# A change to a kernel

A Trainium2 kernel in raw Bass. Each change is traced through the code before it is run; then its result is given, and at the end why.

## The inputs

From the reference program:

~~~python
kernel_name = 'mk_gnn_ffn_d1_gnn_r8_162dd4'
~~~

The reference program's inputs, by name, type and shape:

~~~text
x: float32 [1250, 768]
src: int32 [21250]
dst: int32 [21250]
L0_gnn_W1: float32 [768, 2048]
L0_gnn_att_src1: float32 [4, 512]
L0_gnn_att_dst1: float32 [4, 512]
L0_gnn_b1: float32 [2048]
L0_gnn_W2: float32 [2048, 768]
L0_gnn_att_src2: float32 [1, 768]
L0_gnn_att_dst2: float32 [1, 768]
L0_gnn_b2: float32 [768]
L0_ffn_Wr: float32 [768, 8]
L0_ffn_w1: float32 [8, 768, 384]
L0_ffn_w3: float32 [8, 768, 384]
L0_ffn_w2: float32 [8, 384, 768]
L0_ffn_s1: float32 [768, 384]
L0_ffn_s3: float32 [768, 384]
L0_ffn_s2: float32 [384, 768]
~~~

## The kernel

This version passes the check below. Parts that the changes do not touch are left out, as marked.

~~~python
from contextlib import ExitStack
import numpy as np
import concourse.bass as bass
from concourse import mybir
ALU = mybir.AluOpType
ACT = mybir.ActivationFunctionType
AX = mybir.AxisListType
F32 = mybir.dt.float32
F16 = mybir.dt.float16
BF16 = mybir.dt.bfloat16
I32 = mybir.dt.int32
U32 = mybir.dt.uint32
# ... lines 13 to 18 left out
def build(nc, x, src, dst, W1, as1, ad1, b1, W2, as2, ad2, b2, Wr, w1, w3, w2, s1, s3, s2, out):
    N, D = x.shape
    NE = src.shape[0]
    H, C = as1.shape
    E, _, INNER = w1.shape
    T = 125
    NT = N // T
    KD = D // 128
    CH = C // 128
    NCH = H * CH
# ... lines 29 to 42 left out
    NB = len(DB)
    NG = NB * (CH + 1)
# ... lines 45 to 103 left out
    H1O = [at(o + 8000 * b, [128, 2, 4, CH, T], F16) for b in range(2)]; o += 16000
# ... lines 105 to 115 left out
    HT = [at(o, [128, 2, NCH, T], F16) for o in (o_t, o_h1, o_h1 + 8000, o_y)]
# ... lines 117 to 165 left out
    b1c = small([128, NCH], F32)
    V2F = small([128, NCH, 2], F32)
    V2S = small([128, NCH, 2, 2], F16)
# ... lines 169 to 218 left out
    H1D = dram("h1_d", [NT, 128, 2, NCH, T], F16)
# ... lines 220 to 222 left out
    with ctx:
# ... lines 224 to 318 left out
        s_x2h = sem("x2T_hi")
        s_x2lo = sem("x2T_lo")
        s_wrl = sem("router_loaded")
        s_lg = sem("logits_done")
        s_lgm = sem("logits_shifted")
        s_pe = sem("probs_exp")
        s_wg = [sem(f"ffn_weights_loaded{q}") for q in range(3)]
        s_wgh = sem("ffn_weights_hi")
        s_wgl = sem("ffn_weights_lo")
        s_gdn = sem("gate_done")
        s_udn = sem("up_done")
        s_sg = sem("silu_made")
        s_gx = sem("gate_times_up")
        s_ah = sem("act_hi")
        s_alo = sem("act_lo")
        s_s3 = sem("scores_split")
        s_s3t = sem("scores_transposed")
        s_s3c = sem("scores_rows_made")
        s_sd3 = sem("shared_down_done")
        s_sdc = sem("shared_copied")
        s_sdr = sem("shared_added")
        s_rr = sem("rank_rows_done")
        s_rk = sem("rank_rows_used")
        s_ind = sem("slots_onehot_made")
        s_tk = sem("token_table_done")
        s_tok = sem("token_table_made")
        s_xg = [sem(f"rows_gathered{b}") for b in range(XGN)]
        s_xgt = sem("rows_transposed")
        s_xgh = sem("rows_hi")
        s_xgl = sem("rows_lo")
        s_ed = sem("expert_down_done")
        s_yo = sem("expert_rows_made")
        s_tkf = sem("slot_numbers_made")
        s_wsl = sem("slot_weights_made")
        s_ysc = [sem(f"expert_rows_added_to_out{b}") for b in range(4)]
        s_fin = sem("x2_and_shared_stored")
        block = ctx.enter_context(nc.Block())
        def w1_use(h, k):
            return KD * (h - 1) + k
        def w1_in(h, k):
            if h == 0:
                return W1F[:, k, :], s_wst[0], 16
            u = w1_use(h, k)
            return WST[:, u % 2, 0:C], s_wst[u % 2], 16 * (u // 2 + 1 + (1 - u % 2))
        def step(h, b, i):
            return NT * (NB * h + b) + i
        def ht_use(j):
            return (HT[0], s_ht[0], 16) if j == 0 else (HT[1 + (j - 1) % 3], s_ht[1 + (j - 1) % 3], 16 * (1 + (j - 1) // 3))
        def max_row(h):
            return ROWM[:, :] if 0 < h < H else ROW[:, 0, :]
        def bank2(j):
            return (0, 2, 6)[j % 3]
# ... lines 371 to 391 stand in the diff
        def ffn_weights(n):
            if n == 0:
                return s1, s3, s2
            return w1[n - 1], w3[n - 1], w2[n - 1]
        @block.sync
        def _(sp):
            sp.dma_start(ED[:, 0], src.rearrange("(a q p) -> q a p", a=2, p=T)).then_inc(s_edges, 16)
            sp.dma_start(ED[:, 1], dst.rearrange("(a q p) -> q a p", a=2, p=T)).then_inc(s_edges, 16)
            for n, (a, b) in enumerate(PIECES):
                for r in ROWS:
                    sp.dma_start(XA[r, a:b, :], x[T * a:T * b, :].rearrange("(i p) d -> p i d", p=T)[r]
                                 ).then_inc(s_x[n], 16)
            sp.dma_start(W1F[:, :, :], W1[:, 0:C].rearrange("(k p) c -> p k c", p=128)).then_inc(s_wst[0], 16)
            with nc.allow_non_contiguous_dma(reason="one small column load"):
                sp.dma_start(b1c[:, :], b1.rearrange("(c p) -> p c", p=128)).then_inc(s_bias, 16)
            def load_w(u, view):
                sp.wait_ge(s_wl, KD + max(u - 1, 0))
                sp.dma_start(WST[:, u % 2, :], view).then_inc(s_wst[u % 2], 16)
            def load_w1(h):
                load_al(h)
                load_w1_rows(h, range(KD))
            def load_al(h):
                if h:
                    sp.wait_ge(s_hl, NT * h)
                for r in ROWS:
                    n = r.stop - r.start
                    sp.dma_start(AR1[r, 0, :], as1[h:h + 1, :].to_broadcast([n, C])).then_inc(s_arep, 16)
                    sp.dma_start(AR1[r, 1, :], ad1[h:h + 1, :].to_broadcast([n, C])).then_inc(s_arep, 16)
            def load_w1_rows(h, ks):
                for k in ks:
                    load_w(w1_use(h, k), W1[128 * k:128 * k + 128, C * h:C * h + C])
            def store_xt(i):
                sp.wait_ge(s_xtl, i + 1)
                sp.dma_start(XTD[i], XTR[:, i % 3].rearrange("p a k n -> p (a k n)")).then_inc(s_xts[i % 3], 16)
            def slot_uses(v):
                return 16 * (v // 3 + 1)
            def load_xt(h, i):
                v = NT + NT * h + i
                if v - 3 < NT:
                    sp.wait_ge(s_xts[v % 3], slot_uses(v - 3))
                else:
                    sp.wait_ge(s_proj, v - 3 - NT + 1)
                if h == 0:
                    sp.wait_ge(s_xts[i % 3], slot_uses(i))
                sp.dma_start(XTR[:, v % 3].rearrange("p a k n -> p (a k n)"), XTD[i]).then_inc(s_xts[v % 3], 16)
            def load_v2(ch):
                if ch >= 3:
                    sp.wait_ge(s_vp, 2 * (ch - 2))
                sp.dma_start(WV[ch % 3][:, :], W2[128 * ch:128 * ch + 128, :]).then_inc(s_w2g[ch % 3], 16)
            load_al(0)
            sp.dma_start(A2R[:, 0, :], as2.to_broadcast([128, D])).then_inc(s_a2v, 16)
# ... lines 443 to 450 left out
            for ch in range(3 + NT, NCH):
# ... lines 452 to 465 left out
            def load_masks(h, t):
                u = (NT // 2) * (h - 1) + t
                if u < 2:
                    sp.wait_ge(s_mu, NT)
                else:
                    sp.wait_ge(s_mu, NT * (1 + (u - 2) // (NT // 2)) + 2 * ((u - 2) % (NT // 2)) + 2)
                for r in ROWS:
                    sp.dma_start(MSKL[u % 2][r, :, :],
                                 MSKD[2 * t:2 * t + 2].rearrange("j p n -> p j n")[r]).then_inc(s_ml[u % 2], 16)
            def chain_shift(h):
                sp.wait_ge(s_aac, h + 1)
                sp.dma_start(AAD[h], TR[:, :]).then_inc(s_aad, 16)
                sp.wait_ge(s_aad, 16 * (h + 1))
                if h:
                    sp.wait_ge(s_p1, NT * NB * h)
                    sp.wait_ge(s_p2, NT * NB * h)
                for r in ROWS:
                    sp.dma_start(ROW[r, :, :].rearrange("p a n -> p (a n)"),
                                 AAD[h:h + 1].rearrange("o a n -> o (a n)").to_broadcast([r.stop - r.start, 2 * N])
                                 ).then_inc(s_rows, 16)
            def store_h1(k):
                h, b = divmod(k, NB)
                j0, nj = TB[b].start, len(TB[b])
                sp.wait_ge(s_y6, CH * (k + 1))
                for part in range(2):
                    sp.dma_start(H1D[j0:j0 + nj, :, part, CH * h:CH * h + CH, :].rearrange("j p c n -> p j (c n)"),
                                 H1O[k % 2][:, part, 0:nj, :, :].rearrange("p j c n -> p j (c n)")
                                 ).then_inc(s_h1s[k % 2], 16)
            load_w1(1)
            sp.wait_ge(s_vp, 2 * NCH)
            chain_row(0)
            for i in range(3):
                load_xt(1, i)
            for j in range(NT):
                sp.wait_ge(s_mm, j + 1)
                for r in ROWS:
                    sp.dma_start(MSKD[j, r], MSK[r, j % 2, :]).then_inc(s_ms[j % 2], 16)
            for i in range(3, 6):
                load_xt(1, i)
            chain_shift(0)
            for i in range(6, NT):
                load_xt(1, i)
            for b in range(2):
                sp.wait_ge(s_ms[b], 32 * (NT // 2))
            def load_w2(ch):
                if ch == 0:
                    sp.wait_ge(s_mu, NT * H)
                if ch >= 3:
                    sp.wait_ge(s_w2l, ch - 2)
                u = NCH + ch
                sp.dma_start(W2G[u % 3][:, :], W2[128 * ch:128 * ch + 128, :]).then_inc(s_w2g[u % 3], 16)
            for h in range(H):
                if h + 1 < H:
                    if h:
                        store_h1(NB * h - 1)
                        for i in range(3, NT):
                            load_xt(h + 1, i)
# ... lines 523 to 533 stand in the diff
                        load_w1_rows(h + 2, range(2, KD))
                    chain_shift(h + 1)
                    if h + 2 < H:
                        for t in range(2):
                            load_masks(h + 2, t)
                    else:
# ... lines 540 to 561 stand in the diff
                if j == 0:
                    sp.wait_ge(s_h1s[(NB * H - 3) % 2], 32 * ((NB * H - 3) // 2 + 1))
                    sp.wait_ge(s_h1s[(NB * H - 4) % 2], 32 * ((NB * H - 4) // 2 + 1))
                    sp.wait_ge(s_p6, NT * NB * H)
                elif j == 1:
                    sp.wait_ge(s_a2, NB * H - 1)
                    sp.wait_ge(s_h1s[(NB * H - 2) % 2], 32 * ((NB * H - 2) // 2 + 1))
                elif j == 2:
                    sp.wait_ge(s_a2, NB * H)
                    sp.wait_ge(s_h1s[(NB * H - 1) % 2], 32 * ((NB * H - 1) // 2 + 1))
                elif j >= 4:
                    sp.wait_ge(s_pj2, j - 2)
                sp.dma_start(place[:, :, :, :].rearrange("p a c n -> p (a c n)"),
                             H1D[j].rearrange("p a c n -> p (a c n)")).then_inc(arrived, 16)
            load_ht(0)
            store_h1(NB * H - 2)
            load_ht(1)
            sp.wait_ge(s_w2l, NCH)
            for t in range(2):
                load_masks(H, t)
            store_h1(NB * H - 1)
            chain_row(H)
            load_ht(2)
            load_ht(3)
            for t in range(2, 5):
                load_masks(H, t)
            load_ht(4)
            chain_shift(H)
            for j in range(5, NT):
                load_ht(j)
            sp.wait_ge(s_pj2, NT)
            for r in ROWS:
                sp.dma_start(B2R[r, :], b2.rearrange("(o d) -> o d", o=1).to_broadcast([r.stop - r.start, D])
                             ).then_inc(s_bias, 16)
            for j in range(NT):
                for r in ROWS:
                    sp.dma_start(X2[r, j, :], x[T * j:T * j + T, :][r]).then_inc(s_xr[j], 16)
            sp.wait_ge(s_p4, NT * NB * (H + 1))
            def weight_part(n, q):
                w = ffn_weights(n)[q]
                place = WG0 if n == 0 and q < 2 else WG
                sp.dma_start(place[:, HALF * q:HALF * q + HALF].rearrange("p (k i) -> p k i", i=w.shape[1]),
                             w.rearrange("(k p) i -> p k i", p=128)).then_inc(s_wg[q], 16)
            weight_part(0, 0)
            weight_part(0, 1)
            def store_xn(i):
                sp.wait_ge(s_xn2, i + 1)
                for r in ROWS:
                    sp.dma_start(XND[T * i:T * i + T, :][r], XN2[r, i % 2, :]).then_inc(s_xns[i % 2], 16)
            for i in range(NT - 1):
                store_xn(i)
            sp.wait_ge(s_at2, NT)
# ... lines 614 to 631 left out
        def _(pool):
# ... lines 633 to 656 left out
            for ch in range(NCH):
# ... lines 658 to 739 left out
        def _(act):
# ... lines 741 to 751 left out
            def h_hi(h, i):
                act.wait_ge(s_proj, NT * h + i + 1)
                if h >= 2 and i == 0:
                    act.wait_ge(s_att, NG * (h - 1))
                A(HB[h % 2][:, i, 0, :], PS[0:T, 6 + i % 2, :], ACT.Copy, scale=1.0 / SW).then_inc(s_hh, 1)
# ... lines 757 to 770 left out
            for i in range(NT):
                h_hi(0, i)
                while k * NT < 2 * NCH * (i + 1):
# ... lines 774 to 797 left out
            def p_hi(h, b, i):
# ... lines 799 to 803 left out
                elif h:
                    act.wait_ge(s_att, NG * (h - 1) + (CH + 1) * (b + 1))
                if q == 0:
                    act.wait_ge(s_ctok, 1)
                A(P[:, i, 0, lo:lo + n], TMP[:, q % NTMP, 0:n], ACT.Copy).then_inc(s_p5, 1)
            p_made = [0] * (H + 1)
            def p_steps(h, n):
                for u in range(p_made[h], min(p_made[h] + n, NT * NB + 2)):
                    if u == 0:
                        p_branch(h, 0, 0)
                    if u + 1 < NT * NB:
                        p_branch(h, *divmod(u + 1, NT))
                    if u < NT * NB:
                        p_exp(h, *divmod(u, NT))
                    if 1 <= u <= NT * NB:
                        p_hi(h, *divmod(u - 1, NT))
                p_made[h] = min(p_made[h] + n, NT * NB + 2)
            def y_step(h, b, c):
                g = CH * h + c
                y = CH * (NB * h + b) + c
                n = DB[b][1]
                act.wait_ge(s_y1, y + 1)
                if y >= 1:
                    act.wait_ge(s_y3, y)
                if y == 0:
                    act.wait_ge(s_bias, 16)
                A(RB[:, 0:n], YB[:, y % 3, 0:n], ACT.Relu, bias=b1c[:, g:g + 1], scale=1.0 / SX
                  ).then_inc(s_yr, 1)
                A(YB[:, y % 3, 0:n], YB[:, y % 3, 0:n], ACT.Exp, bias=b1c[:, g:g + 1], scale=1.0 / SX
                  ).then_inc(s_y2, 1)
            def y_hi(h, b, c):
                k = NB * h + b
                y = CH * k + c
                n, nj = DB[b][1], len(TB[b])
                act.wait_ge(s_y3, y + 1)
                if c == 0 and k >= 2:
                    act.wait_ge(s_h1s[k % 2], 32 * (k // 2))
                    act.wait_ge(s_a2, k - 1)
                A(H1O[k % 2][:, 0, 0:nj, c, :], YB[:, y % 3, 0:n].rearrange("p (j n) -> p j n", n=T), ACT.Copy, scale=SX
                  ).then_inc(s_y5, 1)
            def w2_hi(ch):
                if ch == 9:
                    act.wait_ge(s_att, NG * (H - 1))
                u = NCH + ch
                act.wait_ge(s_w2g[u % 3], 16 * (u // 3 + 1))
                A(W2S[ch][:, 0, :], W2G[u % 3][:, :], ACT.Copy, scale=SW).then_inc(s_w2h, 1)
            for j in range(NT):
                act.wait_ge(s_mt, j + 1)
                if j >= 2:
                    act.wait_ge(s_ms[j % 2], 32 * (j // 2))
                    act.wait_ge(s_mu, j - 1)
                A(MSK[:, j % 2, :].rearrange("p (a i n) -> p a i n", a=2, n=T), blocks16(PH, T, 2 * (j % 3)),
                  ACT.Relu, bias=1.0, scale=-1.0).then_inc(s_act, 1)
                act.wait_ge(s_act, j + 1)
                A(MSK[:, j % 2, :], MSK[:, j % 2, :], ACT.Copy, scale=NEG).then_inc(s_mm, 1)
# ... lines 859 to 870 stand in the diff
                    if c >= 0:
                        y_step(h, b, c)
                    p_steps(h, cur // 2)
                    if h + 1 < H:
                        p_steps(h + 1, NEXT_STEPS[g] // 2)
                    if c >= 0:
                        y_hi(h, b, c)
                    p_steps(h, cur - cur // 2)
                    if h + 1 < H:
                        p_steps(h + 1, NEXT_STEPS[g] - NEXT_STEPS[g] // 2)
                    if h + 2 < H and g in W1_AT:
# ... lines 882 to 887 stand in the diff
                b = bank2(j)
                A(H2[j][:, 0, 0:D].rearrange("p (a n) -> p a n", a=2), PS[0:T, b:b + 2, 0:DH], ACT.Copy,
                  scale=1.0 / SW).then_inc(s_h2h, 1)
            act.wait_ge(s_wrl, 16)
            A(WRS[:, :, 0, :], WRG[:, :, :], ACT.Copy, scale=SW).then_inc(s_wh, 1)
            for j in range(NT):
                p_steps(H, P2_STEPS[j])
                h2_hi(j)
            assert p_made[H] == NT * NB + 2
            def x2t_hi(i):
                act.wait_ge(s_x2t, i + 1)
                b = 2 * (i % 2)
                A(X2T[:, 0, :, T * i:T * i + T].rearrange("p (a k) n -> p a k n", a=2),
                  PS[:, b:b + 2, 0:375].rearrange("p a (k n) -> p a k n", n=T), ACT.Copy).then_inc(s_x2h, 1)
            for j in range(NT):
                act.wait_ge(s_var, len(PIECES) + 1 + j)
                A(SD[:, j:j + 1], MV[:, j, 1:2], ACT.Sqrt).then_inc(s_sd, 1)
                if j:
                    x2t_hi(j - 1)
            def ffn_hi(n, q):
                act.wait_ge(s_wg[q], 16 * (n + 1))
                if n == 0:
                    act.wait_ge(s_at2, NT)
                if n >= 2 and q == 0:
                    if n == 2:
                        act.wait_ge(s_sd3, NT)
                    else:
                        act.wait_ge(s_ed, 4 * (n - 2))
                A(WS[n % 2][:, 0, HALF * q:HALF * q + HALF], (WG0 if n == 0 and q < 2 else WG)[:, HALF * q:HALF * q + HALF], ACT.Copy,
                  scale=SW).then_inc(s_wgh, 1)
            ffn_hi(0, 0)
            x2t_hi(NT - 1)
            ffn_hi(0, 1)
            ffn_hi(0, 2)
            act.wait_ge(s_lgm, 1)
            A(LG[:, :, :], LG[:, :, :], ACT.Exp).then_inc(s_pe, 1)
            def silu(n, w):
                act.wait_ge(s_gdn, n + 1)
                if n >= 2:
                    act.wait_ge(s_alo, n - 1)
                A(SG[:, n % 2, 0:w], PS[:, 6, 0:w], ACT.Silu, scale=1.0 / (SX * SW)).then_inc(s_sg, 1)
            def act_hi(n, dst_, w):
                act.wait_ge(s_gx, n + 1)
                A(dst_, SG[:, n % 2, 0:w], ACT.Copy).then_inc(s_ah, 1)
            for n in range(9):
                lo, w = BLK[n % 3]
                silu(n, w)
                act_hi(n, AB[:, 0, n // 3, lo:lo + w], w)
                if 1 <= n <= 3:
                    ffn_hi(1, n - 1)
            for j in range(NT):
                act.wait_ge(s_sd3, j + 1)
# ... lines 940 to 983 left out
        def _(dve):
# ... lines 985 to 1032 left out
            def h_lo(h, i):
                q = NT * h + i
                if i == 0:
                    dve.wait_ge(s_arep, 64 * (h + 1))
                dve.wait_ge(s_hh, q + 1)
                for a in range(2):
                    V.tensor_tensor_reduce(HB[h % 2][:, i, 1, :], PS[0:T, 6 + i % 2, :], AR1[:, a, :],
                                           1.0 / (SX * SW), 0.0, ALU.mult, ALU.add, AL[:, a, h, i:i + 1]
                                           ).then_inc(s_dve, 1)
                    made[0] += 1
                    dve.wait_ge(s_dve, made[0])
                V.scalar_tensor_tensor(HB[h % 2][:, i, 1, :], PS[0:T, 6 + i % 2, :], 1.0 / SW,
                                       HB[h % 2][:, i, 0, :], ALU.mult, ALU.subtract).then_inc(s_hl, 1)
# ... lines 1046 to 1054 left out
            for i in range(NT):
# ... lines 1056 to 1059 left out
                h_lo(0, i)
# ... lines 1061 to 1102 left out
            dve.wait_ge(s_va, 2 * NCH)
# ... lines 1104 to 1151 left out
            def p_steps(h, n):
                for u in range(p_made[h], min(p_made[h] + n, NT * NB + 2)):
                    if u < NT * NB:
                        p_leaky(h, *divmod(u, NT))
                    if 1 <= u <= NT * NB:
                        p_count(h, *divmod(u - 1, NT))
                    if 2 <= u:
                        p_lo(h, *divmod(u - 2, NT))
                p_made[h] = min(p_made[h] + n, NT * NB + 2)
            for j in range(NT):
                chain_max(0, j)
                if j % 3 == 2:
                    h_lo(1, j // 3)
            chain_shift(0)
            chain_shift_rows(0)
            def den_read(h, b):
                a = NG * h + (CH + 1) * b
                n = DB[b][1]
                dve.wait_ge(s_att, a + 1)
                V.reciprocal(RDEN[:, 0:n], PS[:, a % 4, 0:n]).then_inc(s_rd, 1)
            def att_read(h, b, c):
                a = NG * h + (CH + 1) * b + c + 1
                y = CH * (NB * h + b) + c
                n = DB[b][1]
                if c == 0:
                    dve.wait_ge(s_rd, NB * h + b + 1)
                dve.wait_ge(s_att, a + 1)
                if y >= 3:
                    dve.wait_ge(s_y6, y - 2)
                V.tensor_tensor(YB[:, y % 3, 0:n], PS[:, a % 4, 0:n], RDEN[:, 0:n], ALU.mult).then_inc(s_y1, 1)
            def y_elu(h, b, c):
                y = CH * (NB * h + b) + c
                n = DB[b][1]
                dve.wait_ge(s_y2, y + 1)
                V.scalar_tensor_tensor(YB[:, y % 3, 0:n], YB[:, y % 3, 0:n], -1.0, RB[:, 0:n], ALU.add,
                                       ALU.min).then_inc(s_y3, 1)
            def h1_lo(h, b, c):
                k = NB * h + b
                y = CH * k + c
                n, nj = DB[b][1], len(TB[b])
                dve.wait_ge(s_y5, y + 1)
                V.scalar_tensor_tensor(H1O[k % 2][:, 1, 0:nj, c, :], YB[:, y % 3, 0:n].rearrange("p (j n) -> p j n", n=T),
                                       SX, H1O[k % 2][:, 0, 0:nj, c, :], ALU.mult, ALU.subtract).then_inc(s_y6, 1)
            def a2_add(k):
                j0, nj = TB[k % NB].start, len(TB[k % NB])
                dve.wait_ge(s_a2, k + 1)
                if k:
                    dve.wait_ge(s_a2r, k)
                V.tensor_tensor(A2C[:, 2 * j0:2 * j0 + 2 * nj], A2C[:, 2 * j0:2 * j0 + 2 * nj], PS[0:T, 4, 0:2 * nj], ALU.add
                                ).then_inc(s_a2r, 1)
            def w2_lo(ch):
                dve.wait_ge(s_w2h, ch + 1)
# ... lines 1204 to 1215 stand in the diff
                    cur = CUR_STEPS[h][g]
                    if c < 0:
                        den_read(h, b)
                    else:
                        att_read(h, b, c)
                    if h + 1 < H and g == ROW_AT:
                        chain_row(h + 1)
                    if h + 1 < H and g == SHIFT_AT:
                        chain_shift_rows(h + 1)
                    p_steps(h, cur // 2)
                    if h + 1 < H:
                        p_steps(h + 1, NEXT_STEPS[g] // 2)
                    if c >= 0:
                        y_elu(h, b, c)
                    if c == 1 and NB * h + b:
                        a2_add(NB * h + b - 1)
                    if h + 1 < H and MAX_STEPS[g]:
                        for j in range(maxed, maxed + MAX_STEPS[g]):
                            chain_max(h + 1, j)
                        maxed += MAX_STEPS[g]
                        if maxed == NT:
                            chain_shift(h + 1)
                    p_steps(h, cur - cur // 2)
                    if h + 1 < H:
                        p_steps(h + 1, NEXT_STEPS[g] - NEXT_STEPS[g] // 2)
                    if c >= 0:
                        h1_lo(h, b, c)
                    if h + 2 < H and g in W1_AT:
# ... lines 1244 to 1249 stand in the diff
            V.tensor_scalar(AL[:, 1, H, :], A2C[:, 1:2 * NT:2], 1.0 / (SX * SW), None, ALU.mult).then_inc(s_a2r, 1)
            dve.wait_ge(s_a2r, NB * H + 1)
            chain_row(H)
            def h2_lo(j):
                dve.wait_ge(s_h2h, j + 1)
                b = bank2(j)
                V.memset(H2[j][:, 0, D:D + 1], 1.0).then_inc(s_h2l, 1)
                V.memset(H2[j][:, 1, D:D + 1], 0.0).then_inc(s_h2l, 1)
                V.scalar_tensor_tensor(H2[j][:, 1, 0:D].rearrange("p (a n) -> p a n", a=2),
                                       PS[0:T, b:b + 2, 0:DH], 1.0 / SW,
                                       H2[j][:, 0, 0:D].rearrange("p (a n) -> p a n", a=2), ALU.mult,
                                       ALU.subtract).then_inc(s_h2l, 1)
            dve.wait_ge(s_wh, KD * H + 1)
            V.scalar_tensor_tensor(WRS[:, :, 1, :], WRG[:, :, :], SW, WRS[:, :, 0, :], ALU.mult, ALU.subtract
                                   ).then_inc(s_wl, 1)
            h2_lo(0)
            for j in range(NT):
                chain_max(H, j)
            chain_shift(H)
            h2_lo(1)
            chain_shift_rows(H)
            for j in range(2, NT):
                p_steps(H, P2_STEPS[j])
                h2_lo(j)
            def x2t_lo(i):
                dve.wait_ge(s_x2h, i + 1)
                b = 2 * (i % 2)
                V.tensor_tensor(X2T[:, 1, :, T * i:T * i + T].rearrange("p (a k) n -> p a k n", a=2),
                                PS[:, b:b + 2, 0:375].rearrange("p a (k n) -> p a k n", n=T),
                                X2T[:, 0, :, T * i:T * i + T].rearrange("p (a k) n -> p a k n", a=2),
                                ALU.subtract).then_inc(s_x2lo, 1)
            for j in range(NT):
                dve.wait_ge(s_at2, j + 1)
                b = 4 + 2 * (j % 2)
                link(V.reciprocal(ZZ[:, j:j + 1], PS[0:T, b + 1, DH - 1:DH]))
                link(V.tensor_scalar(ZZ[:, j:j + 1], ZZ[:, j:j + 1], 1.0 / SX, None, ALU.mult))
                dve.wait_ge(s_xb, j + 1)
                link(V.scalar_tensor_tensor(X2[:, j, 0:DH + 1], PS[0:T, b, 0:DH + 1], ZZ[:, j:j + 1],
                                            X2[:, j, 0:DH + 1], ALU.mult, ALU.add))
                V.scalar_tensor_tensor(X2[:, j, DH + 1:D], PS[0:T, b + 1, 0:DH - 1], ZZ[:, j:j + 1],
                                       X2[:, j, DH + 1:D], ALU.mult, ALU.add).then_inc(s_x2, 1)
                dve.wait_ge(s_x2, j + 1)
                norm(X2, BS, MV, (j,), len(PIECES) + 1 + j)
                if j >= 2:
                    dve.wait_ge(s_x2t, j - 1)
                    dve.wait_ge(s_xns[j % 2], 32 * (j // 2))
                V.tensor_scalar(XN2[:, j % 2, :], X2[:, j, :], MV[:, j, 0:1], SD[:, j:j + 1], ALU.subtract,
                                ALU.mult).then_inc(s_xn2, 1)
                if j:
                    x2t_lo(j - 1)
            def ffn_lo(n, q):
# ... lines 1301 to 1437 left out
        def _(pe):
# ... lines 1439 to 1459 left out
            def proj(h, tiles=range(NT)):
                pe.wait_ge(s_wl, KD * (h + 1))
                for i in tiles:
                    v = NT + NT * h + i
                    pe.wait_ge(s_xts[v % 3], 16 * (v // 3 + 1))
                    if i == 0 and h == 0:
                        pe.wait_ge(s_xtl, NT)
                    if NT * h + i >= 2:
                        pe.wait_ge(s_hl, NT * h + i - 1)
                    for k in range(KD):
                        ins = mm3(PS[0:T, 6 + i % 2, :], lambda a: XTR[:, v % 3, a, k, :],
                                  lambda b: W1S[:, k, b, :], k == 0, k == KD - 1)
                    ins.then_inc(s_proj, 1)
            def chain_row(h):
                if h < H:
                    pe.wait_ge(s_hl, NT * (h + 1))
                else:
                    pe.wait_ge(s_a2r, NB * H + 1)
                nc.tensor.transpose(PS[0:NT, 5, 0:T], AL[:, 0, h, :], idf[0:T, 0:T]).then_inc(s_alt, 1)
            def chain_shift(h):
                pe.wait_ge(s_aa, h + 1)
                nc.tensor.transpose(PS[0:2 * NT, 5, 0:T], AA[:, :, :].rearrange("p a i -> p (a i)"),
                                    idf[0:T, 0:T]).then_inc(s_aat, 1)
            proj(0)
            chain_row(0)
            pe.wait_ge(s_ol, NT)
            pe.sem_inc(s_cm, 1)
            pe.sem_inc(s_gu, 1)
            with pe.Fori(0, NC // GC) as g:
                n = 0
                for c in range(GC):
                    pe.wait_ge(s_ce, 1 + GC * g)
                    for q, (kind, t) in enumerate(jobs[c]):
                        col = (t + GT * g) if kind == "e" else (KT + t + 2 * g)
                        if n % PG == 0:
                            pe.wait_ge(s_or, g * NJ + min(n + PG, NJ))
                        ins = M(PS[0:T, c, 0:KC], OL[:, bass.ds(col, 1), :], OR[:, n % RO, :], start=q == 0,
                                stop=q == len(jobs[c]) - 1)
                        ins.then_inc(s_cm, 1)
                        n += 1
            pe.wait_ge(s_cs, 1)
            M(PS[:, 7, 0:1], onesf[:, :], MX[:, 0:1], start=True, stop=True).then_inc(s_once, 1)
            pe.wait_ge(s_cs, 2)
            total = pe.value_load(flag[0:1, 0:1])
            with pe.If(total != TOTAL):
                with pe.Fori(0, NC) as c:
                    pe.wait_ge(s_gk, 2 * c + 1)
                    M(PS[0:T, 5, 0:KC], OL[:, 0, :], iok[:, :], start=True, stop=False)
                    with pe.Fori(0, KA // 2) as t:
                        for u in range(2):
                            pe.wait_ge(s_go, c * KA + 2 * t + u + 1)
                            M(PS[0:T, 5, 0:KC], OL[:, bass.ds(2 * t + u, 1), :], OR[:, u, :], start=False,
                              stop=False).then_inc(s_gu, 1)
                    M(PS[0:T, 5, 0:KC], OL[:, 0, :], iok[:, :], start=False, stop=True).then_inc(s_gd, 1)
            pe.wait_ge(s_ctok, 1)
            for j in range(NT):
                if j >= 3:
                    pe.wait_ge(s_mm, j - 2)
                b = 2 * (j % 3)
                for i in range(NT):
                    ins = nc.tensor.transpose(PH[0:T, col16(b, i):col16(b, i) + T], CT[:, i, T * j:T * j + T], idh[0:T, 0:T])
                ins.then_inc(s_mt, 1)
                if j % 3 == 2:
# ... lines 1523 to 1529 stand in the diff
                lo, n = DB[b]
                if a_ >= 4:
                    k0, c0 = divmod(a_ - 4, CH + 1)
                    if c0 == 0:
                        pe.wait_ge(s_rd, k0 + 1)
                    else:
                        pe.wait_ge(s_y1, CH * k0 + c0)
                else:
                    pe.wait_ge(s_mm, NT)
                for i in range(NT):
                    if c < 0:
                        pe.wait_ge(s_p6, step(h, b, i) + 1)
                        for part in range(2):
                            ins = M(PS[:, t, 0:n], ones[:, :], P[:, i, part, lo:lo + n],
                                    start=i == 0 and part == 0, stop=i == NT - 1 and part == 1)
                    else:
                        hb = HB[h % 2]
                        for pa, pb in ((0, 0), (0, 1), (1, 0)):
                            ins = M(PS[:, t, 0:n], hb[:, i, pa, 128 * c:128 * c + 128],
                                    P[:, i, pb, lo:lo + n], start=i == 0 and pa + pb == 0,
                                    stop=i == NT - 1 and pa == 1)
                        if c == CH - 1 and i < NT - 1:
                            ins.then_inc(s_pf, 1)
                ins.then_inc(s_att, 1)
            def al2(k):
                h, b = divmod(k, NB)
                pe.wait_ge(s_y6, CH * (k + 1))
                if k:
                    pe.wait_ge(s_a2r, k)
                for j in range(len(TB[b])):
                    for c in range(CH):
                        ins = mm3(PS[0:T, 4, 2 * j:2 * j + 2], lambda a: H1O[k % 2][:, a, j, c, :],
# ... lines 1562 to 1569 stand in the diff
                        al2(NB * h + b - 1)
                    if h + 1 < H and g == ROW_AT:
                        chain_row(h + 1)
# ... lines 1573 to 1578 stand in the diff
                if j < 2:
                    pe.wait_ge(s_y1, CH * NB * H - 2 + 2 * j)
                if j >= 3:
                    pe.wait_ge(s_h2l, 3 * (j - 2))
                b = bank2(j)
                for ch in range(NCH):
                    if j == 0:
                        pe.wait_ge(s_w2l, ch + 1)
                        if ch == NCH // 2:
                            al2(NB * H - 1)
                        if ch == NCH - 4:
                            chain_row(H)
                    for q in range(2):
                        ins = mm3(PS[0:T, b + q, 0:DH], lambda a: ht[:, a, ch, :],
                                  lambda r: W2S[ch][:, r, DH * q:DH * q + DH], ch == 0, ch == NCH - 1)
                ins.then_inc(s_pj2, 1)
                if j == 2:
                    chain_shift(H)
            def x2_T(i):
                pe.wait_ge(s_xn2, i + 1)
                if i >= 2:
                    pe.wait_ge(s_x2lo, i - 1)
                b = 2 * (i % 2)
                for k in range(KD):
                    ins = nc.tensor.transpose(PS[:, b + k // 3, T * (k % 3):T * (k % 3) + T],
                                              XN2[:, i % 2, 128 * k:128 * k + 128], idf[0:T, 0:T])
                ins.then_inc(s_x2t, 1)
            pe.wait_ge(s_aac, H + 1)
            pe.wait_ge(s_h2l, 3 * (NT - 1))
            for j in range(NT):
                if j >= 2:
                    pe.wait_ge(s_x2, j - 1)
                b = 4 + 2 * (j % 2)
                for i in range(NT):
                    if j == 0:
                        pe.wait_ge(s_h2l, 3 * (i + 1))
                    for b_ in range(NB):
                        if j == TB[b_].start:
                            pe.wait_ge(s_p6, step(H, b_, i) + 1)
                    for q, (lo, n) in enumerate(((0, DH + 1), (DH + 1, DH))):
                        ins = mm3(PS[0:T, b + q, 0:n], lambda a: P[:, i, a, T * j:T * j + T],
                                  lambda r: H2[i][:, r, lo:lo + n], i == 0, i == NT - 1)
                ins.then_inc(s_at2, 1)
                if j:
                    x2_T(j - 1)
            def logits(j):
                for k in range(KD):
                    ins = mm3(PS[0:T, 5, E * j:E * j + E], lambda a: X2T[:, a, k, T * j:T * j + T],
                              lambda r: WRS[:, k, r, :], k == 0, k == KD - 1)
                return ins
            pe.wait_ge(s_wl, KD * H + 1)
            pe.wait_ge(s_x2, NT - 1)
# ... lines 1631 to 1761 left out
~~~

## The check

Each version is built for the chip and then run in the instruction-level simulator with its race detector on. The run must end, and the outputs must be finite and agree with the reference within bounds. A version can fail by a data race, a semaphore race, a deadlock, NaN or inf, wrong values, a read of memory that it has not written, or a refusal by the build. The simulator fills memory that was never written with NaN and refuses most reads of bytes that still belong to an earlier tile.

## Change 1, to the kernel above

~~~diff
--- before.py
+++ after.py
@@ -371,21 +371,22 @@
         def mask_use(h, j):
             u = (NT // 2) * (h - 1) + j // 2
             return u % 2, 32 * (u // 2 + 1)
-        PJ_STEPS = [2, 1, 1, 0]
-        CUR_STEPS = [[3, 3, 2, 2, 2, 2, 2, 2, 0, 0, 0, 0, 0, 0, 0],
-                     [2, 2, 2, 2, 2, 2, 2, 0, 0, 0, 0, 0, 0, 0, 0],
-                     [2, 2, 2, 2, 2, 2, 2, 0, 0, 0, 0, 0, 0, 0, 0],
+        PJ_AT = CH
+        PJ_STEPS = [2, 1, 1]
+        CUR_STEPS = [[2, 2, 2, 2, 2, 0, 0, 0, 0, 0, 0, 0, 0, 0, 0],
+                     [2, 2, 2, 2, 2, 0, 0, 0, 0, 0, 0, 0, 0, 0, 0],
+                     [2, 2, 2, 2, 2, 0, 0, 0, 0, 0, 0, 0, 0, 0, 0],
                      [4, 4, 3, 3, 3, 3, 0, 0, 0, 0, 0, 0, 0, 0, 0]]
-        MAX_STEPS = [0, 0, 2, 2, 2, 2, 2, 0, 0, 0, 0, 0, 0, 0, 0]
-        NEXT_STEPS = [0, 0, 0, 0, 0, 0, 0, 0, 0, 0, 1, 2, 2, 2, 2]
-        W1_AT = {3: 0, 4: 1, 5: 2, 6: 3, 7: 4, 8: 5}
-        ROW_AT, SHIFT_AT = 1, 8
+        MAX_STEPS = [0, 0, 0, 0, 0, 0, 4, 3, 3, 0, 0, 0, 0, 0, 0]
+        NEXT_STEPS = [0, 0, 0, 0, 0, 0, 0, 0, 0, 0, 0, 2, 3, 3, 4]
+        W1_AT = {5: 0, 6: 1, 7: 2, 8: 3, 10: 4, 11: 5}
+        ROW_AT, SHIFT_AT = 5, 9
         P2_STEPS = [0, 0, 0, 0, 6, 6, 6, 6, 6, 2]
         def w2_at(h, g):
             if h == H - 2:
-                return range(g - 8, g - 7) if g >= 8 else range(0)
+                return range(g - 12, g - 11) if g >= 12 else range(0)
             if h == H - 1:
-                return range(min(7 + g, NCH), min(8 + g, NCH))
+                return range(min(3 + g, NCH), min(4 + g, NCH))
             return range(0)
         HALF = 2304
         ROWS = (slice(0, 112), slice(112, T))
@@ -523,11 +524,12 @@
                     else:
                         for t in range(2):
                             load_masks(1, t)
+                    store_h1(NB * h)
                     chain_row(h + 1)
-                    load_masks(h + 1, 2)
                     if h + 2 < H:
                         load_al(h + 2)
                         load_w1_rows(h + 2, range(2))
+                    load_masks(h + 1, 2)
                     load_masks(h + 1, 3)
                     load_masks(h + 1, 4)
                     if h + 2 < H:
@@ -540,22 +542,18 @@
                         sp.dma_start(WRG[:, :, :], Wr.rearrange("(k p) e -> p k e", p=128)).then_inc(s_wrl, 16)
                         for ch in range(3):
                             load_w2(ch)
-                    store_h1(NB * h)
                     if h + 2 < H:
                         for i in range(3):
                             load_xt(h + 2, i)
-                    else:
-                        for ch in range(3, 7):
-                            load_w2(ch)
                     store_h1(NB * h + 1)
                 else:
-                    for ch in range(7, 10):
+                    for ch in range(3, 6):
                         load_w2(ch)
                     store_h1(NB * h - 1)
-                    for ch in range(10, 14):
+                    for ch in range(6, 10):
                         load_w2(ch)
                     store_h1(NB * h)
-                    for ch in range(14, NCH):
+                    for ch in range(10, NCH):
                         load_w2(ch)
             def load_ht(j):
                 place, arrived, value = ht_use(j)
@@ -859,12 +857,7 @@
                 if j % 3 == 2:
                     h_hi(1, j // 3)
             for h in range(H):
-                if h + 1 < H:
-                    for i in range(NT // 3 if h == 0 else 0, NT):
-                        h_hi(h + 1, i)
-                        p_steps(h, PJ_STEPS[h])
-                else:
-                    p_steps(h, 4)
+                p_steps(h, (12, 1, 1, 4)[h])
                 for g in range(NG):
                     b, c = g // (CH + 1), g % (CH + 1) - 1
                     cur = CUR_STEPS[h][g]
@@ -882,6 +875,10 @@
                         w1_hi(h + 2, (W1_AT[g],))
                     for ch in w2_at(h, g):
                         w2_hi(ch)
+                    if g == PJ_AT and h + 1 < H:
+                        for i in range(NT // 3 if h == 0 else 0, NT):
+                            h_hi(h + 1, i)
+                            p_steps(h, PJ_STEPS[h])
                 assert p_made[h] == NT * NB + 2
             def h2_hi(j):
                 act.wait_ge(s_pj2, j + 1)
@@ -1204,12 +1201,7 @@
                 V.scalar_tensor_tensor(W2S[ch][:, 1, :], W2G[(NCH + ch) % 3][:, :], SW, W2S[ch][:, 0, :], ALU.mult,
                                        ALU.subtract).then_inc(s_w2l, 1)
             for h in range(H):
-                if h + 1 < H:
-                    for i in range(NT // 3 if h == 0 else 0, NT):
-                        h_lo(h + 1, i)
-                        p_steps(h, PJ_STEPS[h])
-                else:
-                    p_steps(h, 4)
+                p_steps(h, (12, 1, 1, 4)[h])
                 maxed = 0
                 for g in range(NG):
                     b, c = g // (CH + 1), g % (CH + 1) - 1
@@ -1244,6 +1236,10 @@
                         w1_lo(h + 2, (W1_AT[g],))
                     for ch in w2_at(h, g):
                         w2_lo(ch)
+                    if g == PJ_AT and h + 1 < H:
+                        for i in range(NT // 3 if h == 0 else 0, NT):
+                            h_lo(h + 1, i)
+                            p_steps(h, PJ_STEPS[h])
             a2_add(NB * H - 1)
             dve.wait_ge(s_a2r, NB * H)
             link(V.tensor_scalar(AL[:, 0, H, :], A2C[:, 0:2 * NT:2], 1.0 / (SX * SW), None, ALU.mult))
@@ -1523,7 +1519,6 @@
                     proj(1, (j // 3,))
             pe.wait_ge(s_hl, NT + 3)
             chain_shift(0)
-            proj(1, range(NT // 3, NT))
             def att(h, b, c):
                 a_ = NG * h + (CH + 1) * b + c + 1
                 t = a_ % 4
@@ -1562,8 +1557,6 @@
                                   lambda r: V2S[:, CH * h + c, r, :], c == 0, c == CH - 1)
                 ins.then_inc(s_a2, 1)
             for h in range(H):
-                if h and h + 1 < H:
-                    proj(h + 1)
                 for g in range(NG):
                     b, c = g // (CH + 1), g % (CH + 1) - 1
                     if c == 1 and NB * h + b:
@@ -1573,6 +1566,8 @@
                     if h + 1 < H and g == SHIFT_AT:
                         chain_shift(h + 1)
                     att(h, b, c)
+                    if g == PJ_AT and h + 1 < H:
+                        proj(h + 1, range(NT // 3 if h == 0 else 0, NT))
             for j in range(NT):
                 ht, arrived, value = ht_use(j)
                 pe.wait_ge(arrived, value)
~~~

### Trace

1. The hunks, in order.
 - Tables: `PJ_AT = CH`, shorter `PJ_STEPS` and `CUR_STEPS`, `MAX_STEPS` moved to g=6..8, `NEXT_STEPS` to g=11..14, `W1_AT` to 5..11, `ROW_AT` 5, `SHIFT_AT` 9. `w2_at` gives ch 0..2 at h=2 and ch 3..15 at h=3.
 - SP: `store_h1(NB * h)` goes before `chain_row(h + 1)`, `load_masks(h + 1, 2)` goes after the first two W1 rows, and the `load_w2` ranges become 0..2, 3..5, 6..9, 10..15.
 - ACT and DVE: `p_steps(h, (12, 1, 1, 4)[h])` comes first, and the `h_hi`/`h_lo` loop moves to the end of g=4.
 - PE: `proj(1, 3..9)` and `proj(h+1)` move to after `att` at g=4 (banks 6 and 7; XTR, W1S, HB, s_proj, s_hl).

2. Sizes. `CUR_STEPS` has 4 rows of 15, so H=4 and NG=15. W1 heads fill a 512-wide bank, so CH=4 and NB=3. "10 tables" of `P2_STEPS` give NT=10, and 375=3·125 with two halves gives KD=6. NT*NB+2 = 32.

3. Do the step totals reach 32?
 - h=0: 12+10+7·2 = 36, capped at 32.
 - h=1 and h=2: 12 from NEXT (2+3+3+4), +1, +10, +10 = 33.
 - h=3: 12+4+20 = 36.
 The ACT assert `p_made[h] == NT * NB + 2` holds.

4. Are the P blocks ready when PE needs them? `att` with c<0 waits for `s_p6` at `step(h, b, i) + 1` up to i=9. Block 0 needs `p_lo` of step 9, made at u=11, so 12 steps. h=0 has 12 at once, h=1 and h=2 have 12 after g=14, and h=3 has 16. Block 1 (g=5) needs 22 steps: h=0 has 12+2·5=22, h=1 has 23, h=3 has 33 by g=4. Block 2 needs 32, reached after the g=4 loop (36 and 33, capped). DVE's first wait at g=5 is in `den_read`, after those steps. ACT and DVE split the counts identically.

5. Can the moved proj deadlock at h=0? SP issues `load_xt(1, 6)`: v=26, so it waits for s_proj ≥ 14, which is tile 3, now after `att` g=4. SP stands there. Issued before it are the edges, bias, masks stores and `chain_shift(0)` (s_rows), which is all that the printed lines of g=0..4 need before the moved proj. `y_hi` for k=0 waits on no store. PE reaches g=4 with `s_rd ≥ 1`, runs proj tile 3 with xt(1,3), and SP goes on. Tile i waits for `s_hl ≥ 10+i-1`; DVE does `h_lo(1, i)` after its g=4 work, whose inputs come from earlier PE work. No cycle.

6. For h=1: SP does `store_h1(2)` (s_y6 ≥ 12, head 0's end), then `load_xt(2, 3)` waits for s_proj ≥ 21, which is proj(2,0). Tiles 0..2 were loaded in iteration 0, after s_proj ≥ 18..20. Meanwhile `y_hi` k=3 needs store 1 (iteration 0) and k=4 (g=6) needs store 2. Both are ahead in SP order.

7. Does `store_h1(NB * h)` before `chain_row` block the chain? It waits for `s_y6 ≥ 4(3h+1)`, posted by `h1_lo(h,0,3)` at g=4, before the `h_lo` loop. PE `chain_row(h+1)` at g=5 waits for `s_hl ≥ 10(h+2)`, which DVE's `h_lo` loop at g=4 posts. DVE `chain_row` is at g=5, and the first `chain_max(h+1)` is at g=6. The interior of SP and DVE `chain_row` is left out.

8. Masks against W1 rows. SP `load_w1_rows(h+2, 0..1)` needs s_wl ≥ 6h+11 and 6h+12, the previous head's split, done. `load_masks(h+1, 2)` has u=5h+2 and needs s_mu ≥ 10(h+1)+2, from chain_max j=1 at g=6, which uses masks 0 and 1 already loaded. t=3 needs j=3 (g=6). t=4 needs j=5 (g=7). At g=7 DVE runs j=4,5,6 before `w1_lo(h+2, 2)`, so SP passes mask 4 and loads W1 row 2 (s_wl ≥ 6h+13, from g=5). Row 3 needs 6h+14 (g=6), row 4 needs 6h+15 (g=7, used g=10), row 5 needs 6h+16 (g=8, used g=11). g=8 runs j=7,8,9. No circular wait.

9. Is W1S overwritten under proj(h+1)? The first `w1_hi(h+2)` is at g=5. ACT has already passed `act.wait_ge(s_proj, NT * h + i + 1)` for tile 9 of head h+1 at g=4, which closes it. `w1_lo` follows `h_lo` of tile 9 on DVE in the same way.

10. HB. `h_hi(h+1, 0)` with h+1≥2 waits for `s_att ≥ NG*h`, so head h-1, the same buffer's last reader, is finished. `att(h)` reads HB without its own wait on s_hl. PE's `chain_row(h)` at g=5 of the previous head waited for `s_hl ≥ NT*(h+1)`, and `h_lo` waits for s_hh, so both halves are ordered. For h=0 the `chain_row(0)` before the loop does it.

11. PSUM. proj tile 0 of head h+1 writes bank 6 after `s_hl ≥ NT*(h+1)-1`, the prior reader of bank 6. att uses banks 0..3, al2 bank 4, the chains bank 5. The Trainium skill's PSUM page makes any two engines on one bank and quadrant a collision. At bank 5 `chain_row(h+1)` follows s_hl ticks that DVE posts after its earlier shift handling; `chain_shift(h+1)` waits for s_aa, posted after g=8's maxima, later than DVE's g=5 row step. att at h=0 waits for `s_mm ≥ NT`, so the transpose banks are read out.

12. Shift chain. DVE finishes maxima at g=8, PE transposes at g=9 before att g=9, and DVE handles rows at g=9. SP `chain_shift(h+1)` waits for `s_p1`, `s_p2 ≥ 30(h+1)`, reached in head h's g=4 loop, so ROW has no live readers. Its first use is at g=11.

13. H1O stores: h=0 gives 0,1; h=1 gives 2,3,4; h=2 gives 5,6,7; h=3 gives 8,9; then 10 and 11. Each occurs once. `y_hi` k=11 (g=11) needs store 9, which SP issues after `load_w2(9)` (s_w2l ≥ 7, ch 6 at g=3). k=10 (g=6) needs store 8, after load_w2(3..5), whose waits 1..3 are met at h=2. k=9 needs store 7, which now has only loads 0..2 before it.

14. W2. `w2_at` yields 0,1,2 at g=12..14, then 3+g up to 15 at g=12, then empty: 16 in all. `load_w2(0)` waits for s_mu ≥ 40, met at h=2 g=8. ch 10 at g=7 needs s_w2l ≥ 8 (ch 7, g=4) and store 9 (g=4). ch 15 needs 13 (ch 12, g=9). ch 9 keeps its `s_att ≥ 45`. s_mu = 40 also implies proj(3) is over, so delaying proj to g=4 does not meet the W2 traffic.

15. Shared counts. The DMA page requires the full count per in-flight slot: s_xts, s_wst, s_ml, s_h1s and s_w2g loads each still wait for the consumer of the previous slot user, so no early increment can fill a count. AR1: `load_al(h+2)` waits for `s_hl ≥ 10(h+2)`.

16. Weighing. No cycle, lost wait or double use appears in the printed lines. The riskiest change is SP standing at `load_xt(1, 6)` until PE passes att g=4, closed because `chain_shift(0)` precedes it. Next is the W1S overwrite, closed by `act.wait_ge(s_proj, ...)` in `h_hi`. What remains is the hidden parts of the chains and of `p_branch`. The forecast is that it passes.

Verdict before the run: it passes the check (chance of passing: 85 in 100).

### Result

The version passed the check. It also gave the right result on a Trainium2 chip.

## Why change 1 passed

A near version deadlocked:

~~~text
DeadlockException: Deadlock detected!
simulate(): machine quiescent with 42 timeline(s) still parked — deadlock:
  core 0 I-1871: parked on SemWait { wait: SyncWait { sync_type: semaphore, id: 120, ant_name: Some("weights_in_slot0"), wait_mode: sem_ge_imm, wait_value: Some(80), wait_reg: None }, receive_overhead_ns: 8 }
  core 0 I-385: parked on SemWait { wait: SyncWait { sync_type: semaphore, id: 148, ant_name: Some("mask_used"), wait_mode: sem_ge_imm, wait_value: Some(12), wait_reg: None }, receive_overhead_ns: 0 }
[cut]
~~~

From that version to this one:

~~~diff
--- before.py
+++ after.py
@@ -385,7 +385,7 @@
         def w2_at(h, g):
             if h == H - 2:
-                return range(g - 8, g - 7) if g >= 8 else range(0)
+                return range(g - 12, g - 11) if g >= 12 else range(0)
             if h == H - 1:
-                return range(min(7 + g, NCH), min(8 + g, NCH))
+                return range(min(3 + g, NCH), min(4 + g, NCH))
             return range(0)
         HALF = 2304
@@ -527,8 +527,8 @@
                     store_h1(NB * h)
                     chain_row(h + 1)
-                    load_masks(h + 1, 2)
                     if h + 2 < H:
                         load_al(h + 2)
                         load_w1_rows(h + 2, range(2))
+                    load_masks(h + 1, 2)
                     load_masks(h + 1, 3)
                     load_masks(h + 1, 4)
@@ -546,16 +546,13 @@
                         for i in range(3):
                             load_xt(h + 2, i)
-                    else:
-                        for ch in range(3, 7):
-                            load_w2(ch)
                     store_h1(NB * h + 1)
                 else:
-                    for ch in range(7, 10):
+                    for ch in range(3, 6):
                         load_w2(ch)
                     store_h1(NB * h - 1)
-                    for ch in range(10, 14):
+                    for ch in range(6, 10):
                         load_w2(ch)
                     store_h1(NB * h)
-                    for ch in range(14, NCH):
+                    for ch in range(10, NCH):
                         load_w2(ch)
             def load_ht(j):
~~~

The easiest break is the sync queue's order at h=0. `W1_AT` puts `w1_hi(2, 0)` at g=5, while `MAX_STEPS` puts the first maxima of head 1 at g=6.

`load_masks(1, 2)` has u=2 and waits for s_mu ≥ 10+2 = 12, which is `chain_max(1, 1)` at g=6. `w1_in(2, 0)` has u=6, slot 0, and needs 16·(3+1+1) = 80.

Those are the two waits in the near version's message: "weights_in_slot0" at 80 and "mask_used" at 12. There `load_masks(h + 1, 2)` stood before `load_w1_rows(h + 2, range(2))`. The sync engine parked on the mask wait with the W1 row unissued, and the scalar engine parked at g=5. The vector engine could not reach `chain_max(1, 1)`: at the end of its g=5 `w1_lo(2, 0)` waits for `s_wh`, which the scalar engine posts in `w1_hi(2, 0)`, where it is parked. That closes the cycle.

In this version `load_w1_rows(h + 2, range(2))` comes first. Its waits, s_wl ≥ 11 and 12 at h=0, need only head 1's finished weights, so rows 0 and 1 arrive for g=5 and g=6. The masks then follow the maxima.

The rule comes from the code: a queue blocked on one wait issues nothing behind it, so a load must precede any wait whose producer depends on that load. The message names the waits; the code ties them together.

The trace in hindsight. The forecast was right. Step 8 decided it: rows 0 and 1 wait only on s_wl 6h+11 and 6h+12, and the mask waits are met at g=6 and g=7. It did not say that the reverse order closes a cycle, and step 16 ranked `load_xt(1, 6)` and the W1S overwrite as riskier. The bodies of the vector and sync `chain_row`, of `p_branch` and of `w1_hi`/`w1_lo` are left out; steps 7, 9, 11 and 12 rested partly on them. The result settles those doubts for this version, in the simulator and in the one chip result given.

To carry over. When compute steps are rescheduled, walk the loading queue in order: each wait it blocks on must be met by work that needs no load issued later on that queue, here W1 rows used at g=5 against a mask wait met at g=6.
